# A change to a kernel

A Trainium2 kernel in raw Bass. Each change is traced through the code before it is run; then its result is given, and at the end why.

## The inputs

From the reference program:

~~~python
kernel_name = 'mk_xattn_ffn_d4_seqx_r8_913e8e'
~~~

The reference program's inputs, by name, type and shape:

~~~text
x: float32 [8, 256, 128]
ctx_1024: float32 [8, 64, 128]
L0_xattn_Wq: float32 [128, 128]
L0_xattn_Wkv: float32 [128, 16]
L0_xattn_Wo: float32 [128, 128]
L0_ffn_norm_g: float32 [128]
L0_ffn_norm_b: float32 [128]
L0_ffn_slot_g: float32 [128]
L0_ffn_slot_b: float32 [128]
L0_ffn_scale: float32 [1]
L0_ffn_slot_embeds: float32 [16, 64, 128]
L0_ffn_Wg: float32 [16, 128, 256]
L0_ffn_bg: float32 [16, 256]
L0_ffn_Wu: float32 [16, 128, 256]
L0_ffn_bu: float32 [16, 256]
L0_ffn_Wd: float32 [16, 256, 128]
L0_ffn_bd: float32 [16, 128]
L1_xattn_w_sim: float32 [384]
L1_xattn_b_sim: float32 [1]
L1_xattn_W_qv: float32 [512, 128]
L1_xattn_b_qv: float32 [128]
L1_ffn_gate_w: float32 [64, 128]
L1_ffn_gate_bias: float32 [64]
L1_ffn_Wg: float32 [64, 88, 128]
L1_ffn_Wu: float32 [64, 88, 128]
L1_ffn_Wd: float32 [64, 128, 88]
L1_ffn_Sg: float32 [176, 128]
L1_ffn_Su: float32 [176, 128]
L1_ffn_Sd: float32 [128, 176]
L2_xattn_Wq_w: float32 [128, 128]
L2_xattn_Wq_b: float32 [128]
L2_xattn_Wk_w: float32 [128, 128]
L2_xattn_Wk_b: float32 [128]
L2_xattn_Wv_w: float32 [128, 128]
L2_xattn_Wv_b: float32 [128]
L2_ffn_router_w: float32 [8, 128]
L2_ffn_w1: float32 [128, 1536]
L2_ffn_w2: float32 [1536, 128]
L3_xattn_Wk: float32 [128, 128]
L3_xattn_Wv: float32 [128, 128]
L3_xattn_bv: float32 [128]
L3_xattn_Wq: float32 [128, 128]
L3_xattn_bq: float32 [128]
L3_xattn_Wo: float32 [128, 128]
L3_xattn_bo: float32 [128]
L3_ffn_w1: float32 [512, 128]
L3_ffn_conv_w: float32 [512, 1, 3]
L3_ffn_conv_b: float32 [512]
L3_ffn_w2: float32 [128, 512]
~~~

## The kernel

This version passes the check below. Parts that the changes do not touch are left out, as marked.

~~~python
from contextlib import ExitStack
import concourse.bass as bass
from concourse import mybir
ALU = mybir.AluOpType
ACT = mybir.ActivationFunctionType
AX = mybir.AxisListType
F32 = mybir.dt.float32
BF16 = mybir.dt.bfloat16
F32R = mybir.dt.float32r
P = 128
B, N, D = 8, 256, 128
C = 64
T = B * N
NT = T // P
TB = N // P
NG = NT // 4
H0, HD = 16, D // 16
E0, S0, F0 = 16, 64, 256
ES = E0 * S0
NC0 = ES // P
E1, I1 = 64, 88
NC1 = E1 * I1 // P
G1 = 8
RG = 4
UNITS1 = NC1 * NG
# ... lines 26 to 37 left out
ROWS = ["qv1_b", "v2_b", "o3_b"]
ROW = {name: k for k, name in enumerate(ROWS)}
STEPS0 = 2 * E0
def build_program(nc, A, out):
    with ExitStack() as ctx:
        def sb(name, shape, dt=F32):
            return ctx.enter_context(nc.sbuf_tensor(name, shape, dt))
        def sem(name):
            return ctx.enter_context(nc.semaphore(name))
# ... lines 47 to 50 left out
        ctxT = sb("ctxT", [P, B * C])
# ... lines 52 to 76 left out
        ebias = sb("ebias", [P, E0, 5])
# ... lines 78 to 85 left out
        wv2 = sb("wv2", [P, D])
        rw2 = sb("rw2", [P, E2])
        wq3 = sb("wq3", [P, D])
        wk3 = sb("wk3", [P, D])
# ... lines 90 to 126 left out
        def bank(k):
            return psum[:, k, :]
# ... lines 129 to 148 left out
        slotsT = carve(E0, B, S0)
# ... lines 150 to 213 left out
        v2 = carve(B, D)
# ... lines 215 to 247 left out
        w2q = carve(NC3, D, dt=BF16)
        taken[0] = 8192
        convB = carve(3, HID3)
        taken[0] = 10464
        w3f = carve(3, HID3)
        taken[0] = 19432
        conv_bias = carve(HID3)
        taken[0] = 12000
        w2all = carve(NC2, 2 * P)
        ctx_twice = carve(B, P)
        v3T = carve(B, P)
        bqB = carve(2, P)
        k3T = carve(B * C)
        kq3 = carve(B * C)
        vo3 = carve(B, D)
        x_in = [sem(f"x_in{g}") for g in range(NG)]
        w_k0 = sem("w_k0")
        w_l0 = sem("w_l0")
        w_slots = sem("w_slots")
        w_rest = sem("w_rest")
        ctx_in = sem("ctx_in")
# ... lines 269 to 274 stand in the diff
        dve_step = sem("dve_step")
        xh_hi = sem("xh_hi")
        xh_lo = sem("xh_lo")
        wgu_hi = sem("wgu_hi")
        wgu_lo = sem("wgu_lo")
        wdn_hi = sem("wdn_hi")
        wdn_lo = sem("wdn_lo")
        hh_hi = sem("hh_hi")
        hh_lo = sem("hh_lo")
        rwr_hi = sem("rwr_hi")
        rwr_lo = sem("rwr_lo")
        x_done = sem("x_done")
        ln_var = sem("ln_var")
        ln_rstd = sem("ln_rstd")
        ln_xn = sem("ln_xn")
        ln_tp = sem("ln_tp")
        ln_xnT = sem("ln_xnT")
        se_var = sem("se_var")
        se_n = sem("se_n")
        se_tp = sem("se_tp")
        se_T = sem("se_T")
# ... lines 296 to 376 left out
        qk2_mm = sem("qk2_mm")
        qk2_sb = sem("qk2_sb")
        v2_mm = sem("v2_mm")
        v2_sb = sem("v2_sb")
# ... lines 381 to 454 left out
        REST = ["wqv", "gw1", "sgT", "suT", "sdT", "wq2", "wk2", "wv2", "rw2", "wq3", "wk3", "wv3", "wo3", "w1f", "w2f"]
        @block.sync
        def _(sp):
            xt = A["x"].rearrange("(t p) d -> p t d", p=P)
            sp.dma_start(X[:, 0:4, :], xt[:, 0:4, :]).then_inc(x_in[0], 16)
            for dst, src in ((ctxT[:, :], A["ctxT"]), (wk0[:, :], A["wk0"])):
                sp.dma_start(dst, src).then_inc(w_k0, 16)
            sp.dma_start(wq0[:, :], A["wq0"]).then_inc(w_l0, 16)
            sp.dma_start(X[:, 4:8, :], xt[:, 4:8, :]).then_inc(x_in[1], 16)
            for dst, src in ((ctxTd, A["ctxTd"]), (wv0[:, :], A["wv0"])):
                sp.dma_start(dst, src).then_inc(w_l0, 16)
            for g in range(2, NG):
                sp.dma_start(X[:, 4 * g:4 * g + 4, :], xt[:, 4 * g:4 * g + 4, :]).then_inc(x_in[g], 16)
            for dst, src in ((slot_raw, A["slots"].rearrange("(t p) d -> p t d", p=P)), (cols[:, 0:NCOL], A["cols"]),
                             (scal[:, :], A["scal"].partition_broadcast(P)), (wo0[:, :], A["wo0"]), (ebias[:, :, :], A["ebias"]),
                             (rows[:, :, :], A["rows"].partition_broadcast(P))):
                sp.dma_start(dst, src).then_inc(w_slots, 16)
            for k in range(2):
                sp.dma_start(egu[:, k, :], A["egu"][k, :, :]).then_inc(egu_in[k], 16)
                sp.dma_start(edn[:, k, :], A["edn"][k, :, :]).then_inc(edn_in[k], 16)
            sp.dma_start(gbias[:, :], A["gbias"].partition_broadcast(P)).then_inc(w_rest, 16)
            for dst, name in ((wqv, "wqv"), (gw1, "gw1"), (sgT, "sgT"), (suT, "suT"), (sdT, "sdT"), (wq2, "wq2"), (wk2, "wk2"),
                              (wv2, "wv2"), (rw2, "rw2"), (wq3, "wq3"), (wk3, "wk3"), (wv3, "wv3"), (wo3, "wo3")):
                whole = dst[:, :, :] if len(A[name].shape) == 3 else dst[:, :]
                sp.dma_start(whole, A[name]).then_inc(w_rest, 16)
            def load_egu(e, k, free):
                sp.wait_ge(wgu_lo, free)
                sp.dma_start(egu[:, k, :], A["egu"][bass.ds(e, 1), :, :].rearrange("a p n -> (a p) n")).then_inc(egu_in[k], 16)
            def load_edn(e, k, free):
                sp.wait_ge(ed_ready, free)
                sp.dma_start(edn[:, k, :], A["edn"][bass.ds(e, 1), :, :].rearrange("a p n -> (a p) n")).then_inc(edn_in[k], 16)
            load_egu(2, 0, 2)
            load_egu(3, 1, 4)
            load_edn(2, 0, 2)
            sp.wait_ge(eg_ready, 1)
            sp.dma_start(w1f, A["w1f"]).then_inc(w_rest, 16)
            sp.dma_start(w2f, A["w2f"]).then_inc(w_rest, 16)
            with sp.Fori(1, E0 // 2 - 1) as i:
                load_egu(i * 2 + 2, 0, i * 4 + 2)
                load_edn(i * 2 + 1, 1, i * 4)
                load_egu(i * 2 + 3, 1, i * 4 + 4)
                load_edn(i * 2 + 2, 0, i * 4 + 2)
            load_edn(E0 - 1, 1, STEPS0 - 4)
            sp.wait_ge(x_done, 2 * NT)
            sp.dma_start(ctx_tok, A["ctx"].rearrange("(q p) d -> p q d", p=P)).then_inc(ctx_in, 16)
            def load_gu(c, k, free):
                sp.wait_ge(wgu_lo, free + STEPS0)
                sp.dma_start(w1gu(k), A["w1"][bass.ds(c, 1), :, 0:2 * P].rearrange("a p n -> (a p) n")).then_inc(egu_in[k], 16)
            def load_dn(c, k, free):
                sp.wait_ge(wdn_lo, free)
                sp.dma_start(w1dn(k), A["w1"][bass.ds(c, 1), :, 2 * P:3 * P].rearrange("a p n -> (a p) n")).then_inc(edn_in[k], 16)
# ... lines 506 to 522 stand in the diff
                sp.wait_ge(x_done, 7 * NT + b)
                sp.dma_start(ot[:, a:b, :], X[:, a:b, :]).then_inc(out_done, 16)
            sp.wait_ge(out_done, 16 * len(parts))
        @block.gpsimd
        def _(pool):
            step = [0]
            def then(ins):
                step[0] += 1
                ins.then_inc(pool_step, 1)
                pool.wait_ge(pool_step, step[0])
            pool.memset(neghalf[:, :], -0.5)
            pool.memset(epst[:, :], EPS)
            pool.memset(zero[:, :], 0.0)
            pool.memset(ones[:, :], 1.0)
            then(pool.memset(ident[:, :], 0.0))
            pool.affine_select(out=ident[:, :], in_=ident[:, :], compare_op=ALU.not_equal, fill=1.0, base=0,
                               pattern=[[-1, P]], channel_multiplier=1).then_inc(consts, 1)
            pool.wait_ge(consts, 1)
            then(pool.memset(headmask[:, :], 1.0))
            then(pool.affine_select(out=headmask[:, :], in_=headmask[:, :], compare_op=ALU.is_ge, fill=0.0, base=0,
                                    pattern=[[-HD, H0]], channel_multiplier=1))
            then(pool.affine_select(out=headmask[:, :], in_=headmask[:, :], compare_op=ALU.is_ge, fill=0.0, base=HD - 1,
# ... lines 545 to 578 left out
            def experts0_low():
# ... lines 580 to 595 left out
                with pool.Fori(2, E0 // 2 - 1) as i:
                    expert_pair(i)
                expert_pair(E0 // 2 - 1, True)
# ... lines 599 to 609 left out
            def experts1_low():
# ... lines 611 to 634 left out
                with pool.Fori(1, NC1 // RG - 1) as j:
                    chunk_group(j)
                chunk_group(NC1 // RG - 1, True)
# ... lines 638 to 641 left out
            def w2_low(part):
                c = slice(NC2 // 2 * part, NC2 // 2 * (part + 1))
                pool.wait_ge(wgu_hi, STEPS0 + NC1 + 1 + part)
# ... lines 645 to 665 left out
            for L in range(LAYERS):
# ... lines 667 to 696 left out
                if L == 1:
# ... lines 698 to 704 left out
                    pool.wait_ge(xh_lo, E0)
# ... lines 706 to 729 left out
                if L == 5:
                    pool.wait_ge(ln_xn, NG * 5 + NG)
                    for g in range(NG):
                        r = slice(512 * g, 512 * g + 512)
                        pool.wait_ge(xh_hi, E0 + NG + g + 1)
# ... lines 735 to 743 left out
        def _(act):
            def copy(dst, src):
                return act.activation(dst, src, ACT.Copy)
            def load_table(func):
                act.activation(unused[:, :], epst[:, 0:1], func)
            def ln_evac_group(L, g):
                act.wait_ge(ln_tp, NG * L + g + 1)
                dst = xnT[:, 512 * g:512 * g + 512]
                if L == 1:
                    ins = act.activation(dst, bank(LN_BANKS[1][g]), ACT.Identity, scale=cols[:, COL["norm_g"]:COL["norm_g"] + 1],
                                         bias=cols[:, COL["norm_b"]:COL["norm_b"] + 1])
                else:
                    ins = copy(dst, bank(ln_bank(L, g)))
                ins.then_inc(ln_xnT, 1)
            def ln_evac(L):
                for g in range(NG):
                    ln_evac_group(L, g)
            act.wait_ge(kv_mm, 1)
            copy(krep, bank(5)).then_inc(krep_done, 1)
            def token_rows(g):
                act.wait_ge(ln_tp, g + 1)
                copy(xnT[:, 512 * g:512 * g + 512], bank(4)).then_inc(ln_xnT, 1)
# ... lines 766 to 768 left out
            def weight_rows(u):
# ... lines 770 to 772 left out
                copy(simET[:, u % 2, :], psum[:, 4:6, :].rearrange("p a n -> p (a n)")).then_inc(et_sb, 1)
            token_rows(0)
            queries(0)
            for t in range(NT + 3):
                g = (t + 2) // 4
                if t == 1:
# ... lines 779 to 781 left out
                    for par in range(2):
                        for r in range(2):
                            at = 16 * par + HD * r
                            last = copy(vstrip[C * r:C * r + C, :, par, at:at + HD], vps[C * r:C * r + C])
# ... lines 786 to 791 left out
                if t < NT:
# ... lines 793 to 795 left out
                    act.activation(simE[:, t % 2, :], simS[:, t % 2].rearrange("p h k -> p (h k)"), ACT.Exp).then_inc(exp_done, 1)
                if t == NT:
# ... lines 798 to 802 left out
                    for g in range(2):
                        ln_evac_group(1, g)
            def bexp(k):
# ... lines 806 to 808 left out
                for c in range(2):
                    last = act.activation(qb[:, k % 4, c, :], logit_part(k // 4, 2 * (k % 4) + c, 1).rearrange("p a n -> p (a n)"), ACT.Exp, scale=-1.0,
# ... lines 811 to 818 left out
            ln_evac_group(1, 2)
            bexp(1)
            bexp(2)
            for q in range(4 * B + 2):
                if q + 3 < 4 * B:
                    bexp(q + 3)
                if q == 9:
                    ln_evac_group(1, NG - 1)
# ... lines 827 to 830 left out
            def gate_up0_high(n, i, k, f):
# ... lines 832 to 834 left out
                copy(wgu_pair(f, 0), egu_part(k, f)).then_inc(wgu_hi, 1)
# ... lines 836 to 847 left out
            def row_evac(b):
                act.wait_ge(least_mm, b * 2 + 2)
                copy(shift_row(b), psum[:, 7, N:2 * N]).then_inc(row_sb, 1)
            def combine_exp(t):
                act.wait_ge(pt_shifted, 4 * (t // TB) + 4)
                part = PT[:, :, P * t:P * t + P]
                act.activation(part, part, ACT.Exp, scale=-1.0).then_inc(pt_sb, 1)
            def eo_low(c):
                act.wait_ge(eoT_tp[0], c + 1)
                copy(eo[:, bass.ds(c, 1), 0:4, 0:D].rearrange("p a b o -> p (a b) o"), bank(6).rearrange("p (b o) -> p b o", o=D)).then_inc(eo_tok[0], 1)
# ... lines 858 to 876 left out
            with act.Fori(2, E0 // 2 - 1) as i:
                expert_pair(i)
            expert_pair(E0 // 2 - 1, True)
            load_table(ACT.Exp)
            eo_evac(E0 - 2, 0, E0 // 2 - 1)
            eo_evac(E0 - 1, 1)
            combine_exp(0)
            eo_low(E0 // 2 - 2)
            eo_low(E0 // 2 - 1)
# ... lines 886 to 890 left out
            ln_evac_group(2, 0)
# ... lines 892 to 895 left out
            ln_evac_group(2, 1)
            sim_rows(1)
            ln_evac_group(2, 2)
            sim_rows(2)
            ln_evac_group(2, 3)
            sim_rows(3)
            for hf in range(2):
                act.wait_ge(sim_sub, hf + 1)
                act.activation(e1[:, 8 * hf:8 * hf + 8, :], s1[:, 8 * hf:8 * hf + 8, :], ACT.Exp).then_inc(sim_exp, 1)
            act.wait_ge(bt_max, 1)
            act.activation(bt[0:B, :], psum[0:B, 7, 0:N], ACT.Exp, bias=bsm[0:B, 0:1], accum_out=bsm[0:B, 1:2]).then_inc(bt_exp, 1)
            for hf in range(2):
                act.wait_ge(aT_tp, hf + 1)
                copy(aT[:, 2 * hf:2 * hf + 2, :], bank(4 + hf).rearrange("p (q n) -> p q n", q=2)).then_inc(aT_sb, 1)
            act.wait_ge(bt_tp, 2)
            copy(btT, psum[:, 7, 256:256 + TB * B]).then_inc(btT_sb, 1)
            for g in range(NG):
                act.wait_ge(hq_mm, g + 1)
                copy(hq_part(hqT, g), bank(HQ_BANKS[g]).rearrange("p (q n) -> p q n", q=2)).then_inc(hq_sb, 1)
            act.wait_ge(hc_mm, 1)
            copy(hcT, psum[:, 7, 288:288 + B]).then_inc(hc_sb, 1)
            for g in range(NG):
                r = slice(512 * g, 512 * g + 512)
                act.wait_ge(ln_tp, NG * 3 + g + 1)
                copy(xnT[:, r], bank(LN_BANKS[3][g])).then_inc(ln_xnT, 1)
                copy(norm_half(g, 0), bank(LN_BANKS[3][g])).then_inc(xh_hi, 1)
            act.wait_ge(x_done, 3 * NT)
            for hf in range(2):
                act.wait_ge(rl_mm, hf + 1)
                act.activation(sc1[:, 8 * hf:8 * hf + 8, :], bank(hf).rearrange("p (t e) -> p t e", e=E1), ACT.Sigmoid).then_inc(rl_sig, 1)
            def gate_up1_high(c, slot, loaded):
# ... lines 927 to 929 left out
                copy(wgu[:, slot, 0, :], w1gu(slot)).then_inc(wgu_hi, 1)
            def down1_high(c, slot, loaded):
# ... lines 932 to 934 left out
                copy(wdn[:, slot, 0, :], w1dn(slot)).then_inc(wdn_hi, 1)
# ... lines 936 to 940 left out
            def hidden1_high(n, s):
# ... lines 942 to 944 left out
                copy(hh[:, s % 4, 0, :], h1[:, s % 2, :]).then_inc(hh_hi, 1)
            gate_up1_high(0, 0, 8 * E0 + 16)
            down1_high(0, 0, 8 * E0 + 16)
            act.wait_ge(pool_made, 2)
            copy(selr[:, :, :], sel1)
            for m in range(2 * NG):
                act.wait_ge(sg_ready, m + 1)
                act.activation(silS[0:I1, m, :], psum[0:I1, 3 + m % 2, :], ACT.Silu)
                copy(uS[0:I1, m, :], psum[0:I1, 5 + m % 2, :]).then_inc(sil_s, 1)
            for g in range(NG):
                act.wait_ge(sd_ready, g + 1)
                copy(oT[:, 512 * g:512 * g + 512], bank(SD_BANKS[g])).then_inc(sd_sb, 1)
            silu1(0, 0)
            silu1(1, 1)
            for q in range(NG):
                act.wait_ge(rw_tp, q + 1)
                copy(rwr[:, 512 * q:512 * q + 512], bank(4 + q)).then_inc(rwr_hi, 1)
            for k in range(2 * RG):
                act.wait_ge(rb_mm, 2 * k + 1)
                copy(rwb[:, k // 2, 1024 * (k % 2):1024 * (k % 2) + 512], bank(4 + 2 * (k % 2))).then_inc(rb_sb[0], 1)
            def chunk_group1(j, last=False):
                for s in range(4 * RG):
# ... lines 967 to 972 left out
                    if s % 4 == 0 and weights:
                        gate_up1_high(j * RG + ahead, ahead % 2, j * (8 * RG) + (8 * E0 + 16 * (ahead // 2) + 16))
                    if s % 4 == 2 and weights:
                        down1_high(j * RG + ahead, ahead % 2, j * (8 * RG) + (8 * E0 + 16 * (ahead // 2) + 16))
            chunk_group1(0)
            with act.Fori(1, NC1 // RG - 1) as j:
                chunk_group1(j)
            chunk_group1(NC1 // RG - 1, True)
            for q in range(NG):
# ... lines 982 to 984 left out
                copy(oT[:, 512 * q:512 * q + 512], bank(4 + q)).then_inc(o1_done, 1)
# ... lines 986 to 988 left out
                    act.wait_ge(ln_xn, NG * L + g)
                for t in range(4 * g, 4 * g + 4):
                    last = act.activation(xn[:, t, :], X[:, t, :], ACT.Identity, scale=rstd[:, t:t + 1], bias=veps[:, t:t + 1])
                last.then_inc(ln_xn, 1)
            def exponentials(n, hf):
                act.wait_ge(sim_sub, 2 * n + hf + 3)
                act.activation(e2[:, 8 * hf:8 * hf + 8, :], s2[:, 8 * hf:8 * hf + 8, :], ACT.Exp, scale=float(D) ** -0.5).then_inc(sim_exp, 1)
            def pairs_evac(n, hf):
                act.wait_ge(e2_tp, 2 * n + hf + 1)
                copy(e2T[:, 512 * hf:512 * hf + 512], bank(PAIRS_T[n] + hf)).then_inc(e2_sb, 1)
            def values_evac(to, hf, count, k):
                act.wait_ge(v2_mm, count)
                copy(to[:, B // 2 * hf:B // 2 * (hf + 1), :].rearrange("p b d -> p (b d)"), bank(k)).then_inc(v2_sb, 1)
            def w2_high(part):
                c = slice(NC2 // 4 * part, NC2 // 4 * (part + 1))
                return copy(w2r[:, 0, c], w2all[:, c])
            for n, name in enumerate(("q2_b", "q3_b")):
                act.activation(bqB[:, n, :], ones[:, :], ACT.Copy, scale=cols[:, COL[name]:COL[name] + 1])
            normalise(4, 0)
            act.wait_ge(qk2_mm, 1)
            act.activation(k2T, bank(4), ACT.Identity, bias=cols[:, COL["k2_b"]:COL["k2_b"] + 1]).then_inc(qk2_sb, 1)
# ... lines 1010 to 1041 stand in the diff
                copy(xnT[:, r], bank(LN_BANKS[5][g])).then_inc(ln_xnT, 1)
            def tokens5_high(g):
                copy(norm_half(g, 0), bank(LN_BANKS[5][g])).then_inc(xh_hi, 1)
            def routed2(hf):
                act.wait_ge(rl_mm, 3 + hf)
                act.activation(pr2[:, 8 * hf:8 * hf + 8, :], psum[:, hf, 256:256 + 8 * E2].rearrange("p (t e) -> p t e", e=E2),
                               ACT.Sigmoid).then_inc(rl_sig, 1)
            tokens5(0)
            tokens5_high(0)
# ... lines 1051 to 1063 stand in the diff
                    act.wait_ge(down_done, DONE1 + n - 3)
                copy(hh[:, n % 4, 0, :], h2[:, n % 2, :]).then_inc(hh_hi, 1)
            act.wait_ge(rw_tp, NG + 1)
            copy(cT[0:3 * E2, 0:1024], bank(4).bitcast(BF16)[0:3 * E2, :]).then_inc(rw_sb, 1)
            for k in (0, 2, 4, 5, 6, 7):
                act.wait_ge(rb_mm, NG * RG + k + 1)
                copy(cB[:, k // NG, 512 * (k % NG):512 * (k % NG) + 512], bank(4 + k % NG)).then_inc(rb_sb[0], 1)
            for n in range(UNITS2 - 1):
                hidden2_high(n)
            for q in range(NG):
                if q == 1:
                    hidden2_high(UNITS2 - 1)
                act.wait_ge(down_done, DONE1 + UNITS2 - NG + q + 1)
                copy(o2T[:, 512 * q:512 * q + 512], bank(4 + q)).then_inc(o2_sb, 1)
            def weights3_high(k):
                copy(hh[:, k, 0, :], w3f[:, k, :]).then_inc(w3_hi, 1)
            normalise(6, 0)
            act.wait_ge(w3_made, 1)
            load_table(ACT.Exp)
            ln_evac_group(6, 0)
            weights3_high(0)
            ln_evac_group(6, 1)
            weights3_high(1)
            ln_evac_group(6, 2)
            exponentials(1, 0)
# ... lines 1089 to 1095 stand in the diff
            load_table(ACT.Silu)
            def token_scale(g):
                act.wait_ge(qi_done, 2 * g + 2)
                for t in range(4 * g, 4 * g + 4):
                    last = act.activation(qa[:, t, :], qa[:, t, :], ACT.Copy, scale=rs3[:, t:t + 1])
                last.then_inc(xq_done, 1)
            def token_high(g):
                act.wait_ge(xq_tp, g + 1)
                copy(padded(0, g), bank(2 + g % 2).rearrange("p (b n) -> p b n", b=2)).then_inc(xq_hi, 1)
            def activated(t):
                q, k = t // 2, t % 2
                act.wait_ge(l1_ready, t + 1)
                if q >= 2:
                    act.wait_ge(ga_done, q - 1)
                act.activation(gt[:, q % 2, k, :], bank(L1_BANKS[t % 4]), ACT.Silu).then_inc(g3_done, 1)
            def scaled_step(u):
                q, ks = STEPS3[u]
                act.wait_ge(qs4_done, u + 1)
                if q >= 2:
                    act.wait_ge(gi_done, q - 1)
                for k in ks:
                    last = act.activation(ga[:, q % 2, k, :], gt[:, q % 2, k, :], ACT.Copy, scale=qs4[:, 2 * q + k:2 * q + k + 1])
                last.then_inc(ga_done, 1)
            def integers_in(u):
# ... lines 1120 to 1124 left out
                copy(giT[:, q % 2, c].rearrange("p c n -> p (c n)"), step_bank(u).bitcast(BF16)[:, P * c.start:P * c.stop]).then_inc(gi_sb, 1)
# ... lines 1126 to 1145 left out
        def _(dve):
# ... lines 1147 to 1198 left out
            def norm_low(L, g):
                dve.wait_ge(xh_hi, E0 + NG * (L // 2 - 1) + g + 1)
# ... lines 1201 to 1299 left out
            def slot_halves(e, k):
# ... lines 1301 to 1304 left out
                dve.tensor_copy(xall[:, 0, r], slots_e).then_inc(xh_hi, 1)
                dve.wait_ge(xh_hi, e + 1)
# ... lines 1307 to 1345 left out
            with dve.Fori(2, E0 // 2 - 1) as i:
                expert_pair(i)
            expert_pair(E0 // 2 - 1, True)
            eo_high(E0 // 2 - 2)
            eo_high(E0 // 2 - 1)
            both = (w1f[:, :], w2f[:, :, :].rearrange("p c o -> p (c o)"))
            def weight_sums():
                dve.wait_ge(w_rest, 16 * (len(REST) + 1))
                for k in range(2):
                    last = dve.tensor_reduce(wsum[:, k:k + 1], both[k], AX.X, ALU.add, apply_absolute_value=True)
                last.then_inc(wsum_done, 1)
            def weight_scales():
                dve.wait_ge(wsum_mm, 1)
                then(dve.tensor_scalar(wm, psum[:, 1, 0:2], 1.0 / (D * HID3), 1e-5, ALU.mult, ALU.max))
                dve.reciprocal(wr, wm).then_inc(wq_done, 1)
            def integer_weights(part):
                k = part % 2
                if part < 2:
                    dve.wait_ge(wq_done, 1)
                    dve.tensor_scalar(both[k], both[k], wr[:, k:k + 1], MAGIC, ALU.mult, ALU.add).then_inc(wq_done, 1)
                elif part < 4:
                    dve.wait_ge(wq_done, k + 2)
                    dve.tensor_scalar(both[k], both[k], MAGIC + 1.0, MAGIC - 1.0, ALU.min, ALU.max).then_inc(wq_done, 1)
                elif part == 4:
                    dve.wait_ge(wq_done, 4)
                    dve.tensor_scalar(both[0], both[0], MAGIC, wm[:, 0:1], ALU.subtract, ALU.mult).then_inc(wq_done, 1)
# ... lines 1372 to 1378 stand in the diff
            for t in range(NT):
                if t == NT // 2:
                    weight_sums()
                dve.wait_ge(comb_ready, t + 1)
                then(dve.reciprocal(rinvA[:, t:t + 1], psum[:, 2 + t % 4, D:D + 1]))
                dve.scalar_tensor_tensor(X[:, t, :], psum[:, 2 + t % 4, 0:D], rinvA[:, t:t + 1], X[:, t, :], ALU.mult, ALU.add)\
                    .then_inc(x_done, 1)
                norm_behind(2, t)
                if t == 1:
                    dve.wait_ge(w_rest, 16 * (len(REST) + 1))
                    dve.tensor_scalar(cw, ctxT[:, :], cols[:, COL["w_sim3"]:COL["w_sim3"] + 1], cols[:, COL["w_sim1"]:COL["w_sim1"] + 1],
                                      ALU.mult, ALU.add).then_inc(cw_done, 1)
                if t == 11:
                    weight_scales()
            for hf in range(2):
                r = slice(8 * hf, 8 * hf + 8)
                sim = bank(2 + hf).rearrange("p (t j) -> p t j", j=C)
                dve.wait_ge(sim_mm, hf + 1)
                then(dve.tensor_reduce(mx1[:, r], sim, AX.X, ALU.max))
                dve.tensor_copy(mx1b.rearrange("p (a q r) -> p q a r", a=TB, q=B // 2)[:, 2 * hf:2 * hf + 2],
                                mx1[:, r].rearrange("p (q a r) -> p q a r", q=2, a=TB))
# ... lines 1400 to 1497 left out
            with dve.Fori(1, NC1 // RG - 1) as j:
# ... lines 1499 to 1516 left out
            def attended(n, L):
                softmax(n, 0)
                denominators(n, 0)
                for t in range(NT):
# ... lines 1521 to 1524 left out
                    if t == 8 and n == 1:
                        dve.wait_ge(w3_hi, 4)
                        dve.tensor_tensor(cbias[C:P], conv_bias[C:P], cbias[C:P].bitcast(F32), ALU.subtract).then_inc(cb_lo, 1)
# ... lines 1528 to 1624 left out
            quant_scale(LAST3)
            integers(LAST3 - 1)
            outputs3(PAIRS - 2)
            integers(LAST3)
            outputs3(LAST3 - 1)
            outputs3(LAST3)
        @block.tensor
        def _(pe):
            def mm(dst, lhsT, rhs, start=True, stop=True):
                return pe.matmul(dst, lhsT=lhsT, rhs=rhs, start=start, stop=stop)
            def product(dst, w, x):
                mm(dst, w(0), x(0), True, False)
                mm(dst, w(0), x(1), False, False)
                return mm(dst, w(1), x(0), False, True)
            def busy(k, n):
                for _ in range(n):
                    mm(psum[:, k, 0:P], ident[:, :], ident[:, :])
            def ln_transpose(L, g):
                if L == 6:
                    busy(4, (15, 4, 0, 0)[g])
                pe.wait_ge(ln_xn, NG * L + g + 1)
# ... lines 1646 to 1653 stand in the diff
                    pe.wait_ge(x_done, 2 * NT + NT)
                if L == 3 and g == 3:
                    pe.wait_ge(ln_xnT, NG * L + 1)
                    pe.wait_ge(xh_lo, 1 + E0)
                for j in range(4):
                    last = pe.transpose(psum[:, into, P * j:P * j + P], xn[:, 4 * g + j, :], ident[:, :])
                last.then_inc(ln_tp, 1)
            def ln_transposes(L):
                for g in range(NG):
                    ln_transpose(L, g)
            def token_rows(g):
                pe.wait_ge(ln_xn, g + 1)
                for j in range(4):
                    last = pe.transpose(psum[:, 4, P * j:P * j + P], xn[:, 4 * g + j, :], ident[:, :])
                last.then_inc(ln_tp, 1)
            def queries(g):
                pe.wait_ge(ln_xnT, g + 1)
                mm(bank(4), wq0[:, :], xnT[:, 512 * g:512 * g + 512]).then_inc(q_mm, 1)
            def similarities(t):
                b = t // TB
                pe.wait_ge(q_sb, t // 4 + 1)
# ... lines 1675 to 1685 left out
            def values(u):
                b = u // TB
                pe.wait_ge(et_sb, u + 1)
                if u == 0:
                    pe.wait_ge(vstrip_done, 1)
                if u >= 1:
                    pe.wait_ge(y_ready, u)
                for k, w in enumerate((vstrip[:, b], ostrip)):
                    for par in range(2):
                        for j in range(4):
                            own, at = slice(32 * j, 32 * j + 32), P * (2 * j + par)
                            last = mm(psum[own, 6, P * k:P * k + P], w[:, par, :], simET[:, u % 2, at:at + P], par == 0, par == 1)
                last.then_inc(av_ready, 1)
# ... lines 1699 to 1718 left out
            mm(bank(5), wk0[:, :], ctxT[:, :]).then_inc(kv_mm, 1)
# ... lines 1720 to 1722 left out
            for t in range(NT + 3):
# ... lines 1724 to 1741 left out
                if grouped:
                    values(t - 2)
# ... lines 1744 to 1761 left out
                else:
                    if 2 <= t <= NT + 1:
                        values(t - 2)
# ... lines 1765 to 1832 left out
            def outputs_T(c):
                pe.wait_ge(eo_sb, c * 2 + 2)
                if not isinstance(c, int) or c < E0 // 2 - 1:
# ... lines 1836 to 1859 left out
            with pe.Fori(2, E0 // 2) as i:
                expert_pair(i)
            down0(STEPS0 - 2, 1, 0, 8 * E0, E0 - 2)
            down0(STEPS0 - 1, 1, 1, 8 * E0)
            outputs_T(E0 // 2 - 1)
# ... lines 1865 to 1876 left out
            for t in range(NT):
                b = t // TB
                pe.wait_ge(eo_tok[b // 4], E0 // 2)
# ... lines 1880 to 1885 left out
                if t == 7:
                    ln_transpose(2, 0)
                    pe.wait_ge(w_rest, 16 * (len(REST) + 1))
                    for q in range(B // 2):
                        last = mm(psum[:, 0, q:q + 1], ctxT[:, P * q:P * q + P], cols[:, COL["w_sim2"]:COL["w_sim2"] + 1])
# ... lines 1891 to 1912 left out
            busy(6, 9)
# ... lines 1914 to 1917 left out
            busy(6, 9)
# ... lines 1919 to 1922 left out
            for u in range(NT // 2):
                if u % 4 == 0:
                    busy(6, 3)
# ... lines 1926 to 1941 left out
            pe.wait_ge(ctx_in, 16)
# ... lines 1943 to 2031 left out
            for m in range(2 * NG):
                if m == 0:
                    pe.wait_ge(xh_lo, NG + E0)
# ... lines 2035 to 2038 left out
            chunk_group1(0, True)
            with pe.Fori(1, NC1 // RG - 1) as j:
                chunk_group1(j)
            chunk_group1(NC1 // RG - 1, False, True)
            def outputs1_T(g):
                pe.wait_ge(o1_done, g + 1)
                if g < 2:
                    pe.wait_ge(nl_done, UNITS1 - 1 + g)
                else:
                    pe.wait_ge(hid_done, UNITS1 - 3 + g)
                for j in range(4):
                    last = pe.transpose(psum[:, g, P * j:P * j + P], oT[:, 512 * g + P * j:512 * g + P * j + P], ident[:, :])
                last.then_inc(ffn_tp, 1)
            for k in (1, 2, 3):
                down1(UNITS1 - 4 + k, UNITS1 - 4 + k, 1, False, True)
                outputs1_T(k - 1)
            outputs1_T(NG - 1)
            def query_bias(n, hf, kT):
                mm(bank(SCORES[n] + hf).rearrange("p (b r j) -> p b r j", r=2, j=C), bqB[:, n, :], twice(kT[:, 4 * C * hf:4 * C * hf + 4 * C]), True, False)
            def scores(n, L, hf, kq):
                for t in range(8 * hf, 8 * hf + 8):
                    pe.wait_ge(ln_xnT, NG * L + t // 4 + 1)
# ... lines 2061 to 2069 stand in the diff
                        last = mm(own, v3T[:, b, :], wo3[:, :], False, b % 4 == 3)
                    else:
                        last = mm(own, ctx_twice[:, b, :], w[:, :], False, b % 4 == 3)
                last.then_inc(v2_mm, 1)
            def pairs_T(n, hf):
                pe.wait_ge(sim_exp, 2 * n + hf + 3)
                for b in range(4 * hf, 4 * hf + 4):
                    last = pe.transpose(psum[:, PAIRS_T[n] + hf, P * (b % 4):P * (b % 4) + P],
                                        e2[:, TB * b:TB * b + TB, :].rearrange("p r j -> p (r j)"), ident[:, :])
                last.then_inc(e2_tp, 1)
            def attend(n, L, t, vals):
                b, own = t // TB, slice(C * (t % TB), C * (t % TB) + C)
                pe.wait_ge(e2_sb, 2 * n + t // 8 + 1)
                if n == 0 and t == 3:
                    pe.wait_ge(ln_xnT, NG * L + NG)
                if t >= 4:
# ... lines 2086 to 2093 stand in the diff
            query_bias(0, 0, k2T)
            ln_transpose(4, 1)
# ... lines 2096 to 2101 stand in the diff
            for t in range(4):
# ... lines 2103 to 2127 stand in the diff
                if g >= 1:
                    pe.wait_ge(ln_xnT, 5 * NG + g)
                    pe.wait_ge(x_done, 5 * NT - 3 + g // 3)
                    for t in range(4 * g - 4, 4 * g):
# ... lines 2132 to 2137 stand in the diff
                if n in (0, UNITS2 // 2):
                    pe.wait_ge(wgu_lo, STEPS0 + NC1 + 1 + n // (UNITS2 // 2))
                if n >= 4:
                    pe.wait_ge(hid_done, DONE1 + n - 3)
                else:
                    pe.wait_ge(xh_lo, E0 + NG + q + 1)
                if n == 0:
                    busy(2, 4)
                    pe.wait_ge(rl_sig, 4)
                product(bank(q), lambda h: w2part(h, c, 0), lambda h: norm_half(q, h)).then_inc(up_ready, 1)
            def down2(n):
                c, q = n // NG, n % NG
                if n < NG:
                    pe.wait_ge(rb_sb[0], 2 * RG + 3 + n)
                pe.wait_ge(hh_hi, DONE1 + n + 1)
                mm(bank(4 + q), w2part(1, c, 1), hh[:, n % 4, 0, :], c == 0, False)
                mm(bank(4 + q), w2part(0, c, 1), hh[:, n % 4, 0, :], False, False)
                pe.wait_ge(hh_lo, DONE1 + n + 1)
                mm(bank(4 + q), w2part(0, c, 1), hh[:, n % 4, 1, :], False, c == NC2 - 1).then_inc(down_done, 1)
            def combine_rows2():
                pe.wait_ge(rw_done, NG + 1)
                for q in range(2):
                    half = bank(4 + q).bitcast(BF16)
# ... lines 2161 to 2167 stand in the diff
                    e, q = k // NG, k % NG
                    if e:
                        pe.wait_ge(rb_sb[q % 2], 2 * RG + q // 2 + 1)
                    mm(bank(4 + q), sel2[0:3 * E2, e, :], cT[0:3 * E2, 512 * q:512 * q + 512]).then_inc(rb_mm, 1)
                pe.wait_ge(rb_sb[0], 2 * RG + 3)
                busy(4, 8)
            def outputs2_T(g):
                pe.wait_ge(o2_sb, g + 1)
                for j in range(4):
                    last = pe.transpose(psum[:, g, P * j:P * j + P], o2T[:, 512 * g + P * j:512 * g + P * j + P], ident[:, :])
                last.then_inc(ffn_tp, 1)
            for n in range(UNITS2 + 3):
                if n < UNITS2:
                    up2(n)
                if n == 3:
                    combine_rows2()
                if n >= 3:
                    down2(n - 3)
                if n >= UNITS2:
                    outputs2_T(n - UNITS2)
            outputs2_T(NG - 1)
            ln_transpose(6, 0)
            pe.wait_ge(ln_xnT, NG * 6 + 1)
            query_bias(1, 0, k3T)
# ... lines 2192 to 2196 left out
            pairs_T(1, 0)
            for t in range(4):
                attend(1, 6, t, vo3)
            query_bias(1, 1, k3T)
            scores(1, 6, 1, kq3)
            for t in range(4, 8):
                attend(1, 6, t, vo3)
            pairs_T(1, 1)
            for t in range(8, NT):
                attend(1, 6, t, vo3)
# ... lines 2207 to 2213 left out
            def first3(t):
# ... lines 2215 to 2218 left out
                into = bank(L1_BANKS[t % 4])
                mm(into, share, cbias, True, False)
                for k in range(3):
                    for half in range(2):
                        mm(into, xpad[:, 0, at + k:at + k + P], hh[:, k, half, :], False, False)
                for k in range(3):
                    last = mm(into, xpad[:, 1, at + k:at + k + P], hh[:, k, 0, :], False, k == 2)
# ... lines 2226 to 2244 left out
            busy(0, 4)
            tokens_T(0)
            busy(0, 5)
# ... lines 2248 to 2264 left out
def kernel(**inputs):
# ... lines 2266 to 2273 left out
    ctxT = ctx.T
    conv = np.concatenate([v["L3_ffn_conv_w"].reshape(HID3, 3), v["L3_ffn_conv_b"].reshape(HID3, 1)], axis=1).T
# ... lines 2276 to 2279 left out
    edn = v["L0_ffn_Wd"].reshape(E0, 2, P, D).transpose(0, 2, 1, 3).reshape(E0, P, 2 * D)
    ebias = np.concatenate([columns(v["L0_ffn_bg"], 2), columns(v["L0_ffn_bu"], 2), columns(v["L0_ffn_bd"], 1)], axis=2)
    def spread(a):
        return a.reshape(RG, 16, I1 // 8, 8, D).transpose(2, 0, 1, 3, 4).reshape(NC1, P, D)
# ... lines 2284 to 2290 left out
    laid = {
        "x": v["x"].reshape(T, D),
        "ctx": ctx,
        "ctxT": ctxT,
        "ctxTd": np.repeat(ctxT.reshape(D, B, 1, C), 2, axis=2).reshape(D, B * 2 * C),
# ... lines 2296 to 2299 left out
        "conv": conv,
# ... lines 2301 to 2317 left out
        "wv2": v["L2_xattn_Wv_w"].T,
        "rw2": v["L2_ffn_router_w"].T,
        "wq3": v["L3_xattn_Wq"],
        "wk3": v["L3_xattn_Wk"].T,
# ... lines 2322 to 2336 left out
~~~

## The check

Each version is built for the chip and then run in the instruction-level simulator with its race detector on. The run must end, and the outputs must be finite and agree with the reference within bounds. A version can fail by a data race, a semaphore race, a deadlock, NaN or inf, wrong values, a read of memory that it has not written, or a refusal by the build. The simulator fills memory that was never written with NaN and refuses most reads of bytes that still belong to an earlier tile.

## Change 1, to the kernel above

~~~diff
--- before.py
+++ after.py
@@ -269,6 +269,7 @@
         egu_in = [sem(f"egu_in{k}") for k in range(2)]
         edn_in = [sem(f"edn_in{k}") for k in range(2)]
         w2_in = sem("w2_in")
+        conv_in = sem("conv_in")
         out_done = sem("out_done")
         consts = sem("consts")
         pool_step = sem("pool_step")
@@ -506,17 +507,19 @@
             for k in range(2):
                 load_gu(k, k, 0)
                 load_dn(k, k, 0)
+            def load_pair(i):
+                for k in range(2):
+                    load_gu(i * 2 + (k + 2), k, i * 2 + (k + 1))
+                    load_dn(i * 2 + (k + 2), k, i * 2 + (k + 1))
+            load_pair(0)
             sp.wait_ge(hid_done, 1)
+            sp.dma_start(convB, A["conv"][0:3].partition_broadcast(P)).then_inc(conv_in, 16)
+            sp.dma_start(conv_bias, A["conv"][3].partition_broadcast(P)).then_inc(conv_in, 16)
+            with sp.Fori(1, NC1 // 2 - 1) as i:
+                load_pair(i)
             sp.dma_start(w2all, A["w2"]).then_inc(w2_in, 16)
             sp.wait_ge(ctx_in, 16)
             sp.dma_start(ctx_twice.rearrange("p b j -> p (b j)"), A["ctxTd"]).then_inc(ctx_in, 16)
-            sp.wait_ge(w2_in, 16)
-            sp.dma_start(convB, A["conv"][0:3].partition_broadcast(P)).then_inc(w2_in, 16)
-            sp.dma_start(conv_bias, A["conv"][3].partition_broadcast(P)).then_inc(w2_in, 16)
-            with sp.Fori(0, NC1 // 2 - 1) as i:
-                for k in range(2):
-                    load_gu(i * 2 + (k + 2), k, i * 2 + (k + 1))
-                    load_dn(i * 2 + (k + 2), k, i * 2 + (k + 1))
             ot = out.rearrange("(t p) d -> p t d", p=P)
             parts = ((0, 4), (4, 8), (8, 12), (12, 14), (14, 15), (15, 16))
             for a, b in parts:
@@ -1010,32 +1013,31 @@
             ln_evac_group(4, 0)
             act.wait_ge(qk2_mm, 2)
             copy(kq2, bank(6)).then_inc(qk2_sb, 1)
+            ln_evac_group(4, 1)
+            load_table(ACT.Exp)
+            ln_evac_group(4, 2)
+            exponentials(0, 0)
             values_evac(v2, 0, 1, 5)
+            pairs_evac(0, 0)
+            ln_evac_group(4, 3)
             act.wait_ge(w2_in, 16)
             act.wait_ge(wgu_lo, STEPS0 + NC1)
             act.wait_ge(wdn_lo, NC1)
             w2_high(0)
-            ln_evac_group(4, 1)
-            load_table(ACT.Exp)
             w2_high(1).then_inc(wgu_hi, 1)
-            ln_evac_group(4, 2)
-            exponentials(0, 0)
-            pairs_evac(0, 0)
-            ln_evac_group(4, 3)
-            values_evac(v2, 1, 2, 7)
             w2_high(2)
             w2_high(3).then_inc(wgu_hi, 1)
+            exponentials(0, 1)
+            values_evac(v2, 1, 2, 4)
+            pairs_evac(0, 1)
+            load_table(ACT.Sigmoid)
             act.wait_ge(qk2_mm, 3)
-            copy(k3T, bank(4)).then_inc(qk2_sb, 1)
-            exponentials(0, 1)
-            pairs_evac(0, 1)
+            copy(k3T, bank(6)).then_inc(qk2_sb, 1)
             act.wait_ge(qk2_mm, 4)
             act.activation(v3T.rearrange("p b (r j) -> p b r j", r=2), twice(bank(5)), ACT.Identity,
                            bias=cols[:, COL["v3_b"]:COL["v3_b"] + 1]).then_inc(qk2_sb, 1)
             act.wait_ge(qk2_mm, 5)
             copy(kq3, bank(4)).then_inc(qk2_sb, 1)
-            load_table(ACT.Sigmoid)
-            values_evac(vo3, 0, 3, 5)
             def tokens5(g):
                 r = slice(512 * g, 512 * g + 512)
                 act.wait_ge(ln_tp, NG * 5 + g + 1)
@@ -1051,13 +1053,14 @@
             normalise(5, 2)
             tokens5(1)
             tokens5_high(1)
-            values_evac(vo3, 1, 4, 4)
+            values_evac(vo3, 0, 3, 5)
             tokens5(2)
             routed2(0)
             tokens5_high(2)
             tokens5(3)
             routed2(1)
             tokens5_high(3)
+            values_evac(vo3, 1, 4, 6)
             def hidden2_high(n):
                 act.wait_ge(hid_done, DONE1 + n + 1)
                 if n >= 4:
@@ -1089,7 +1092,7 @@
             pairs_evac(1, 0)
             ln_evac_group(6, 3)
             weights3_high(2)
-            act.wait_ge(w2_in, 48)
+            act.wait_ge(conv_in, 32)
             copy(cbias, conv_bias).then_inc(w3_hi, 1)
             exponentials(1, 1)
             pairs_evac(1, 1)
@@ -1372,7 +1375,7 @@
             def layer3_weights(part):
                 dve.wait_ge(wq_done, 6)
                 if part < 3:
-                    dve.wait_ge(w2_in, 48)
+                    dve.wait_ge(conv_in, 32)
                     dve.tensor_tensor(w3f[:, part, :], both[0], convB[:, part, :], ALU.mult).then_inc(wq_done, 1)
                 else:
                     dve.tensor_scalar(w2q.rearrange("p c o -> p (c o)"), both[1], MAGIC, None, ALU.subtract).then_inc(w3_made, 1)
@@ -1646,8 +1649,10 @@
                 into = ln_bank(L, g)
                 if g >= 2 and L not in LN_BANKS:
                     pe.wait_ge(ln_xnT, NG * L + g - 1)
-                if L == 5 and g >= 2:
-                    pe.wait_ge(v2_sb, g + 1)
+                if L == 5 and g == 2:
+                    pe.wait_ge(v2_sb, 3)
+                if L == 5 and g == 3:
+                    pe.wait_ge(qk2_sb, 5)
                 if L == 1:
                     pe.wait_ge(ln_xnT, NG + g) if g >= 2 else pe.wait_ge(sim_used, NT)
                 if L == 3 and g == 2:
@@ -2061,9 +2066,10 @@
                     b, at = t // TB, C * (t % 8)
                     last = mm(psum[:, SCORES[n] + hf, at:at + C], xnT[:, P * t:P * t + P], kq[:, C * b:C * b + C], False, t % 8 == 7)
                 last.then_inc(sim_mm, 1)
-            def values(hf, into, w, row):
+            def values_row(into, row):
                 mm(bank(into).rearrange("p (b d) -> p b d", d=D), ones[0:1, :],
                    rows[0:1, ROW[row], :].unsqueeze(1).broadcast_to([1, B // 2, D]), True, False)
+            def values(hf, into, w):
                 for b in range(B // 2 * hf, B // 2 * (hf + 1)):
                     own = psum[:, into, D * (b % 4):D * (b % 4) + D]
                     if w is None:
@@ -2086,8 +2092,7 @@
                     pe.wait_ge(x_done, L * NT + t - 3)
                 mm(psum[:, ATTENDED[n] + t % 4, 0:D], e2T[own, P * b:P * b + P], vals[own, b, :]).then_inc(av2_ready, 1)
             mm(bank(4), wk2[:, :], ctxT[:, :]).then_inc(qk2_mm, 1)
-            pe.wait_ge(ctx_in, 32)
-            values(0, 5, wv2, "v2_b")
+            values_row(5, "v2_b")
             ln_transpose(4, 0)
             pe.wait_ge(qk2_sb, 1)
             mm(bank(6), wq2[:, :], k2T).then_inc(qk2_mm, 1)
@@ -2096,6 +2101,8 @@
             pe.wait_ge(qk2_sb, 2)
             scores(0, 4, 0, kq2)
             ln_transpose(4, 2)
+            pe.wait_ge(ctx_in, 32)
+            values(0, 5, wv2)
             ln_transpose(4, 3)
             pairs_T(0, 0)
             pe.wait_ge(v2_sb, 1)
@@ -2103,25 +2110,25 @@
                 attend(0, 4, t, v2)
             query_bias(0, 1, k2T)
             scores(0, 4, 1, kq2)
-            values(1, 7, wv2, "v2_b")
-            mm(bank(4), wk3[:, :], ctxT[:, :]).then_inc(qk2_mm, 1)
             for t in range(4, 8):
                 attend(0, 4, t, v2)
+            values_row(4, "v2_b")
+            values(1, 4, wv2)
+            pairs_T(0, 1)
             pe.wait_ge(v2_sb, 2)
-            pairs_T(0, 1)
+            for t in range(8, 12):
+                attend(0, 4, t, v2)
+            mm(bank(6), wk3[:, :], ctxT[:, :]).then_inc(qk2_mm, 1)
             mm(bank(5), wv3[:, :], ctxT[:, :]).then_inc(qk2_mm, 1)
-            for t in range(8, NT):
+            for t in range(12, NT):
                 attend(0, 4, t, v2)
-                if t == 9:
-                    pe.wait_ge(qk2_sb, 3)
-                    mm(bank(4), wq3[:, :], k3T).then_inc(qk2_mm, 1)
-                if t == 11:
-                    pe.wait_ge(qk2_sb, 4)
-                    values(0, 5, None, "o3_b")
+            pe.wait_ge(qk2_sb, 3)
+            mm(bank(4), wq3[:, :], k3T).then_inc(qk2_mm, 1)
             ln_transpose(5, 0)
             ln_transpose(5, 1)
-            pe.wait_ge(qk2_sb, 5)
-            values(1, 4, None, "o3_b")
+            pe.wait_ge(qk2_sb, 4)
+            values_row(5, "o3_b")
+            values(0, 5, None)
             for g in range(1, NG + 1):
                 if 2 <= g < NG:
                     ln_transpose(5, g)
@@ -2132,6 +2139,9 @@
                         last = mm(psum[:, t // 8, 256 + E2 * (t % 8):256 + E2 * (t % 8) + E2], xnT[:, P * t:P * t + P], rw2[:, :])
                     if g % 2 == 0:
                         last.then_inc(rl_mm, 1)
+            pe.wait_ge(xh_hi, E0 + NG + 1)
+            values_row(6, "o3_b")
+            values(1, 6, None)
             pe.wait_ge(x_done, 5 * NT)
             def up2(n):
                 c, q = n // NG, n % NG
@@ -2161,7 +2171,7 @@
                     for j in range(8):
                         last = pe.transpose(half[0:3 * E2, P * j:P * j + P], cpk[:, 8 * q + j, :], identb[:, :])
                     last.then_inc(rw_tp, 1)
-                busy(6, 1)
+                pe.wait_ge(v2_sb, 4)
                 pe.wait_ge(pool_made, 3)
                 pe.wait_ge(rw_sb, 2)
                 for k in range(2 * NG):
~~~

### Trace

1. The hunks in order:
 - New semaphore `conv_in`.
 - SP: `load_pair(0)` runs before `wait_ge(hid_done, 1)`. The `convB` and `conv_bias` loads move to `conv_in`, the Fori starts at 1, and `w2all` and `ctx_twice` follow it.
 - ACT, layer 2 attention: new order. Second values half read from bank 4 (was 7), k3T from bank 6 (was 4).
 - ACT, later: `vo3` half 0 moves after `tokens5_high(1)`. Half 1 comes from bank 6 after `tokens5_high(3)`.
 - ACT and DVE: `w2_in, 48` becomes `conv_in, 32`.
 - PE `ln_transpose`: L=5 g=2 waits `v2_sb` 3; g=3 waits `qk2_sb` 5.
 - PE: `values` split into `values_row` plus `values`, and the products reordered.
 - PE: `values(1, 6, None)` after the router loop, and `busy(6, 1)` replaced by `wait_ge(v2_sb, 4)`.

2. SP loop trips. The old Fori(0, 21), with NC1 = 64*88/128 = 44, covered i = 0..20. Now the Python call has i = 0 and the Fori covers 1..20. Trip 0: `load_gu(2,0,1)`, `load_dn(2,0,1)`, `load_gu(3,1,2)`, `load_dn(3,1,2)`. Trip 1 loads chunks 4 and 5 with free 3 and 4; trip 20 loads 42 and 43 with 41 and 42. Each chunk is loaded once, into the same slot, behind the same threshold. `bass.ds(2, 1)` with a plain integer is the form `load_egu(2, 0, 2)` already uses.

3. Could SP block before the conv loads? Trip 0 needs `wgu_lo` at STEPS0+2 and `wdn_lo` at 2, the conversions of chunks 0 and 1. Their raw loads were issued earlier by `load_gu(k, k, 0)` and `load_dn(k, k, 0)`. The printed ACT code converts chunk 0 before the group loop and later chunks at `s % 4 == 0` and `== 2`, without conv data. The calls of `layer3_weights` are in omitted lines, so whether DVE could ask before chunk 1 is converted cannot be read; no printed line makes such a cycle.

4. Are the conv destinations still free? `convB` starts at 8192 and `conv_bias` at 19432, both formerly written after `hid_done` 1. They still follow it, with extra waits before. `w2all` and `ctx_twice` now come later still, so their old owners are at least as finished. The carve sizes are unchanged.

5. Semaphore totals. `conv_in` gets two DMAs of 16, and both readers wait for 32, the full total. The Trainium skill's DMA page says only the full count means all data landed, and that partial counts of DMAs sharing a semaphore mislead; 32 is full. `w2_in` now has one DMA and a wait for 16. `ctx_in`: SP waits for 16 before issuing the second DMA, and PE waits for 32 before `values(0, 5, wv2)` reads `ctx_twice`. The row product issued earlier reads only `ones` and `rows`. These close.

6. PE order for layer 2, by hand: wk2 to bank 4 (`qk2_mm` 1), bias row to 5, transpose 0, kq2 in 6 (2), `query_bias`, transpose 1, scores half 0, transpose 2, values half 0 (`v2_mm` 1), transpose 3, `pairs_T(0,0)`. ACT runs: k2T, evac 0, kq2, evac 1, evac 2, exponentials 0, values half 0, pairs 0, evac 3, then w2. Does any side wait on a later step? `pairs_T` needs `sim_exp` 3, issued before `values_evac`. `attend` t=0 needs `v2_sb` 1 and `e2_sb` 1, and t=3 needs `ln_xnT` 20 from evac 3, ahead of the w2 waits. No cycle.

7. Then PE runs attends 0..3, scores half 1, attends 4..7, values half 1 to bank 4 (`v2_mm` 2), `pairs_T(0,1)`. ACT: w2, exponentials 1, values half 1, pairs 1. Attends 4..7 wait for `x_done` 65..68, DVE's t=0..3. `values_evac(v2, 1, 2, 4)` waits for `v2_mm` 2, whose PE predecessors need only ACT work already issued plus DVE. `pairs_T(0,1)` needs `sim_exp` 4, issued before that evacuation. No circle. Attends 8..11 wait `v2_sb` 2 and `e2_sb` 2; then come wk3 (3) and wv3 (4), which ACT awaits only after pairs 1.

8. Bank ownership. The tables SCORES, PAIRS_T and ATTENDED are in omitted lines. Old ordering gives a reading: the old `wait_ge(v2_sb, 2)` stood directly before `pairs_T(0, 1)` with values in bank 7, consistent with pairs in 6 and 7; scores then fit 4 and 5, attends 0..3. Under it, bank 4 is free at `values_row(4, ...)`, since `pairs_T(0,0)` waited for `sim_exp` 3, after DVE's reading. Bank 6 is free for wk3, since attend waited `e2_sb` 1. Bank 5 is free for wv3, since attends 8..11 waited `e2_sb` 2. Bank 4 is free for wq3 after `v2_sb` 2.

9. Does the row product, separated from `values`, lose its sum? The Trainium skill's PSUM page says a `first_mm` clears bits in its own bank and quadrants. Between `values_row(5)` and `values(0, 5, wv2)` come transposes, bank 6 and the scores; on the reading above none touches bank 5. The other row products are directly followed by their `values`.

10. Layer 5 transposes. The old waits, g=2 on `v2_sb` 3 (bank 5) and g=3 on 4 (bank 4), match banks 5 and 4. Now bank 5 still waits for `v2_sb` 3, and bank 4's last content is kq3, whose copy raises `qk2_sb` to 5. Transposes 0 and 1, presumably in 6 and 7, follow `qk2_sb` 3 (k3T out of 6) and `e2_sb` 2.
 ACT raises `v2_sb` 3 after `tokens5_high(1)`, before `tokens5(2)`, so g=2 does not circle.

11. `values_row(6, "o3_b")`: could `tokens5_high` still be reading bank 6? PE waits `xh_hi` E0+NG+1, covering group 0; in addition the loop's g=4 waited `ln_xnT` 24, which ACT's FIFO reaches after `tokens5_high(2)`. Both candidate groups are finished. The low half for L=5 is on the Pool queue, which cannot read PSUM.

12. Next use of bank 6: `combine_rows2` writes `bank(4 + q)` with q=2. `wait_ge(v2_sb, 4)` stands before that loop, and ACT raises it without needing the combine. `busy(6, 1)` made only throwaway products; its removal drops no wait. `down2` follows. `vo3` half 1 is read much later by `attend(1, ...)` behind PE's own `v2_sb` wait.

13. Forecast: no fault follows from the printed lines. The riskiest new access is the third layer's second values half in bank 6, closed in front by the `xh_hi` and `ln_xnT` waits and behind by `wait_ge(v2_sb, 4)`. What remains open is the omitted bank tables and the place of `layer3_weights`. The version is expected to pass.

Verdict before the run: it passes the check (chance of passing: 82 in 100).

### Result

The version passed the check.

## Why change 1 passed

A near version deadlocked:

~~~text
DeadlockException: Deadlock detected!
simulate(): machine quiescent with 38 timeline(s) still parked — deadlock:
  core 0 I-209: parked on SemWait { wait: SyncWait { sync_type: semaphore, id: 129, ant_name: Some("x_done"), wait_mode: sem_ge_imm, wait_value: Some(116), wait_reg: None }, receive_overhead_ns: 0 }
  core 0 I-2155: parked on SemWait { wait: SyncWait { sync_type: semaphore, id: 133, ant_name: Some("ln_tp"), wait_mode: sem_ge_imm, wait_value: Some(24), wait_reg: None }, receive_overhead_ns: 8 }
[cut]
~~~

From that version to this one:

~~~diff
--- before.py
+++ after.py
@@ -1650,6 +1650,8 @@
                 if g >= 2 and L not in LN_BANKS:
                     pe.wait_ge(ln_xnT, NG * L + g - 1)
-                if L == 5 and g >= 2:
-                    pe.wait_ge(v2_sb, g + 1)
+                if L == 5 and g == 2:
+                    pe.wait_ge(v2_sb, 3)
+                if L == 5 and g == 3:
+                    pe.wait_ge(qk2_sb, 5)
                 if L == 1:
                     pe.wait_ge(ln_xnT, NG + g) if g >= 2 else pe.wait_ge(sim_used, NT)
@@ -2129,8 +2131,4 @@
             values(0, 5, None)
             for g in range(1, NG + 1):
-                if g == 2:
-                    pe.wait_ge(v2_sb, 3)
-                if g == 3:
-                    pe.wait_ge(qk2_sb, 5)
                 if 2 <= g < NG:
                     ln_transpose(5, g)
~~~

The easiest place to break was the fourth transpose group of layer 5. The second `vo3` half now goes to bank 6 and is evacuated last: ACT runs `tokens5(3)`, then `tokens5_high(3)`, then `values_evac(vo3, 1, 4, 6)`, which raises `v2_sb` to 4. `tokens5(3)` waits for `ln_tp` at NG * 5 + 3 + 1 = 24, and only `ln_transpose(5, 3)` brings that.

The near version kept `pe.wait_ge(v2_sb, g + 1)`, so for g = 3 PE waited for `v2_sb` 4 before that transpose. ACT stood before `ln_tp` 24 and PE before `v2_sb` 4: a circle. PE also issues the product that ACT would evacuate, `values(1, 6, None)`, only after the loop. The message prints the wait on `ln_tp` 24; the PE side is cut, so its place is likely. The wait on `x_done` 116 = 7 * 16 + 4 fits SP's first output part, a consequence.

Here g = 3 waits for `qk2_sb` 5, the copy of kq3 out of bank 4, which ACT issues before `tokens5(0)`. g = 2 waits for `v2_sb` 3, raised before `tokens5(2)`. Bank 6 is kept from `combine_rows2` by `pe.wait_ge(v2_sb, 4)`. The rule, from the code: a wait must not need an increment that stands behind the waiter's own next increment.

On a chip. No chip run of this version is shown, and a pass in the simulator leaves that open.

The trace in hindsight. The forecast was right. Step 10 decided it: it gave the new wait of each late group, counted `qk2_sb` to 5, and showed that g = 2 does not circle. It closed g = 3 through bank 4's last content, but did not write out the circle that the old `v2_sb` 4 would have made with `ln_tp` 24.



Steps 8 to 11 rest on the left-out tables SCORES, PAIRS_T, ATTENDED and LN_BANKS. Step 3 leaves the place of the `layer3_weights` calls open. The pass settles, for the simulated schedule, that neither doubt leads to a failure; it does not print the tables.

To carry over. When an evacuation moves later in one engine's queue or into another bank, recheck every wait on its semaphore count: the waiter must not produce, after that wait, something that engine needs before it reaches the evacuation. Then confirm that the replacement wait covers the last reader of the bank actually overwritten.
